# A change to a kernel

A Trainium2 kernel in raw Bass. Each change is traced through the code before it is run; then its result is given, and at the end why.

## The inputs

From the reference program:

~~~python
kernel_name = 'mk_adj_preln_d2_adj_r2_fe60d5'
~~~

The reference program's inputs, by name, type and shape:

~~~text
x: float32 [64, 128, 128]
adj: float32 [128, 128]
L0_gnn_W: float32 [128, 384]
L1_gnn_Wg0: float32 [128, 128]
L1_gnn_bg0: float32 [128]
L1_gnn_Wg1: float32 [128, 128]
L1_gnn_bg1: float32 [128]
L1_gnn_Wih: float32 [4, 512, 128]
L1_gnn_Whh: float32 [4, 512, 128]
L1_gnn_bih: float32 [4, 512]
L1_gnn_bhh: float32 [4, 512]
~~~

## The kernel

This version passes the check below. Parts that the changes do not touch are left out, as marked.

~~~python
from contextlib import ExitStack
import concourse.bass as bass
from concourse import mybir
F32 = mybir.dt.float32
F32R = mybir.dt.float32r
BF16 = mybir.dt.bfloat16
ALU = mybir.AluOpType
ACT = mybir.ActivationFunctionType
AX_X = mybir.AxisListType.X
ds = bass.ds
LN_EPS = 1e-5
MASKED = -1e30
BANK = 512
MAX_SKIP = 4
def gnn_block(
    nc: bass.Bass,
    x: bass.AP,
    adj: bass.AP,
    W_qkv: bass.AP,
    Wg0: bass.AP,
    bg0: bass.AP,
    Wg1: bass.AP,
# ... lines 23 to 28 left out
):
    B, N, D = x.shape
    P = 128
    assert N == P and D == P
    HEADS = 4
    HD = D // HEADS
    SCALE = float(HD) ** -0.5
    GB = BANK // N
    GROUPS = B // GB
    GT = GB * N
    GATES = 4
    SIDE = 4
    STAGES = []
    first = 0
    for p, cb in ((1, 4), (2, 8), (3, 8), (4, 16)):
        rounds = B // cb // SIDE
        STAGES.append((p, cb, rounds, first))
        first += rounds * SIDE * p
    ITEMS = first
    with ExitStack() as ctx:
        def sb(name, shape, dt=F32):
            return ctx.enter_context(nc.sbuf_tensor(name, shape, dt))
        def sem(name):
            return ctx.enter_context(nc.semaphore(name))
        X = sb("X", [P, B, D])
        H_hi = sb("H_hi", [P, B * N], F32R)
        H_lo = sb("H_lo", [P, B * N], F32R)
        W_hi = sb("W_hi", [P, 2, MAX_SKIP, GATES * P], F32R)
        W_lo = sb("W_lo", [P, 2, MAX_SKIP, GATES * P], F32R)
# ... lines 58 to 64 left out
        bg_rows = sb("bg_rows", [1, 2, D])
        bg_f = sb("bg_f", [1, 2, GB, D])
        bg_hi = sb("bg_hi", [1, 2, GB, D], F32R)
        bg_lo = sb("bg_lo", [1, 2, GB, D], F32R)
        ones_row = sb("ones_row", [1, P], F32R)
        ones_f = sb("ones_f", [1, P])
        bias_rows = sb("bias_rows", [2 * MAX_SKIP * GATES, P])
        bias_2 = sb("bias_2", [P, 2 * MAX_SKIP * GATES])
        bias = sb("bias", [P, MAX_SKIP * GATES])
# ... lines 74 to 80 left out
        released = sb("released", [P, 2])
        rmax = sb("rmax", [P, HEADS * GB])
        rec = sb("rec", [P, GB * HEADS])
        S_hi = sb("S_hi", [P, SIDE, BANK], F32R)
        S_lo = sb("S_lo", [P, SIDE, BANK], F32R)
        arena = sb("arena", [P, 21 * BANK + 2 * GB * HEADS])
        at = [0]
        def take(n):
            v = arena[:, at[0]:at[0] + n]
            at[0] += n
            return v
# ... lines 92 to 104 left out
        C = MAX_SKIP * GATES
        wst = [X[:, B - 2 * C:B - C, :], X[:, B - C:B, :]]
        EARLY = (B - 2 * C) // GB
        at[0] = 0
        sig_i = take(2 * BANK).rearrange("p (s n) -> p s n", s=2)
        tanh_g = take(2 * BANK).rearrange("p (s n) -> p s n", s=2)
        sig_f = take(2 * BANK).rearrange("p (s n) -> p s n", s=2)
        sig_o = take(SIDE * BANK).rearrange("p (s n) -> p s n", s=SIDE)
        cell = take(SIDE * BANK).rearrange("p (s n) -> p s n", s=SIDE)
        ig = take(2 * BANK).rearrange("p (s n) -> p s n", s=2)
        tanh_c = take(2 * BANK).rearrange("p (s n) -> p s n", s=2)
        h_f = take(2 * BANK).rearrange("p (s n) -> p s n", s=2)
        at[0] = 0
        h_out = take(2 * BANK).rearrange("p (s n) -> p s n", s=2)
        assert at[0] <= 21 * BANK
        ps = ctx.enter_context(nc.psum_tensor("ps", [P, 8, BANK], F32))
        psS = ps[:, 0:HEADS, :]
        psA = ps[:, 4, :]
        psB = ps[:, 5, :]
# ... lines 124 to 130 left out
        bg_copied = sem("bg_copied")
        bg_hi_ready = sem("bg_hi_ready")
        bg_ready = sem("bg_ready")
# ... lines 134 to 178 left out
        H_ready = sem("H_ready")
        gate_sums = sem("gate_sums")
        gate_acts = sem("gate_acts")
        ig_ready = sem("ig_ready")
        fc_ready = sem("fc_ready")
        cells = sem("cells")
        tanhs = sem("tanhs")
        h_f_ready = sem("h_f_ready")
        s_hi_ready = sem("s_hi_ready")
        steps = sem("steps")
        h_sum = sem("h_sum")
        hT_out = sem("hT_out")
        out_ready = sem("out_ready")
        out_stored = sem("out_stored")
        block = ctx.enter_context(nc.Block())
        def tokens(T, chunk, p, cb, t):
            v = T[:, ds(chunk * (cb * N), cb * N)].rearrange("k (b n) -> k b n", n=N)
            return v[:, :, 0:N // p * p].rearrange("k b (w q) -> k b w q", q=p)[:, :, :, t]
        def width(p, cb):
            return cb * (N // p)
        class Step:
            def __init__(self, k, at=None):
                at = k if at is None else at
                self.k, self.par, self.at = k, at % 2, at
                self.front, self.mid, self.back = at < GROUPS, 1 <= at <= GROUPS, 2 <= at
                self.next1, self.next2 = at + 1 < GROUPS, at + 2 < GROUPS
                self.prep = at == 1
        def pipeline(eng, iteration):
            iteration(Step(0))
            iteration(Step(1))
            iteration(Step(2))
            iteration(Step(3))
            with eng.Fori(0, (GROUPS - 6) // 2) as r:
                iteration(Step(r * 2 + 4, 4))
                iteration(Step(r * 2 + 5, 5))
            for k in range(GROUPS - 2, GROUPS + 2):
                iteration(Step(k))
        @block.sync
        def _(sp):
            def load(g):
                sp.dma_start(X[:, ds(g * GB, GB), :],
                             x[ds(g * GB, GB), :, :].rearrange("b n d -> n b d")).then_inc(x_loaded, 16)
            load(0)
            sp.dma_start(adj_sb[:], adj).then_inc(w_loaded, 16)
            sp.dma_start(bg_rows[:, 0, :], bg0.rearrange("(a n) -> a n", a=1)).then_inc(bg_loaded, 16)
            sp.dma_start(bg_rows[:, 1, :], bg1.rearrange("(a n) -> a n", a=1)).then_inc(bg_loaded, 16)
            sp.wait_ge(x_loaded, 16)
            load(1)
            sp.dma_start(wst[0], Wih.rearrange("p (c j) i -> j (p c) i", j=P)).then_inc(lstm_w_loaded, 16)
            sp.dma_start(wst[1], Whh.rearrange("p (c j) i -> j (p c) i", j=P)).then_inc(lstm_w_loaded, 16)
            with sp.Fori(2, EARLY) as g:
                sp.wait_ge(x_loaded, g * 16)
                load(g)
            sp.wait_ge(wT_done, 2 * MAX_SKIP)
            with sp.Fori(EARLY, GROUPS) as g:
                sp.wait_ge(x_loaded, g * 16)
                load(g)
            with sp.Fori(0, GROUPS) as g:
                sp.wait_ge(out_ready, g + 1)
                sp.dma_start(out[ds(g * GB, GB), :, :].rearrange("b n d -> n b d"),
                             X[:, ds(g * GB, GB), :]).then_inc(out_stored, 16)
            sp.wait_ge(out_stored, 16 * GROUPS)
        @block.gpsimd
        def _(pool):
            g_ = nc.gpsimd
            g_.memset(minus_half[:], -0.5)
            g_.memset(eps[:], LN_EPS)
            g_.memset(ident[:], 0.0)
            g_.memset(v_sb[:, :, :, :, HD:HD + 1], 1.0).then_inc(pool_chain, 1)
            pool.wait_ge(pool_chain, 1)
            g_.affine_select(out=ident[:], in_=ident[:], compare_op=ALU.not_equal, fill=1.0, base=0,
                             pattern=[[-1, P]], channel_multiplier=1).then_inc(pool_chain, 1)
            pool.wait_ge(pool_chain, 2)
            g_.tensor_copy(ident_bf[:], ident[:]).then_inc(consts, 1)
            def rsqrt(layer, g, var, ve, done):
                pool.wait_ge(var, g + 1)
                g_.tensor_tensor(veps[:, layer, :], mv[:, layer, :, 1], eps[:], ALU.add).then_inc(ve, 1)
                pool.wait_ge(ve, g + 1)
                g_.tensor_tensor(rstd[:, layer, :], veps[:, layer, :], minus_half[:], ALU.pow).then_inc(done, 1)
            rsqrt(0, 0, var1, veps1, rstd1)
            rsqrt(0, 1, var1, veps1, rstd1)
            def iteration(s):
                if s.next2:
                    rsqrt(0, s.k + 2, var1, veps1, rstd1)
                if s.mid:
                    rsqrt(1, s.k - 1, var2, veps2, rstd2)
            pipeline(pool, iteration)
            done = 0
            for p, cb, rounds, first in STAGES:
                n_cols = width(p, cb)
                if p == 1:
                    continue
                with pool.Fori(0, rounds) as r:
                    for t in range(1, p):
                        for c in range(SIDE):
                            n = r * (SIDE * p) + (first + t * SIDE + c)
                            pool.wait_ge(gate_acts, n * 4 + (8 + 2))
                            pool.wait_ge(cells, n + 1)
                            g_.tensor_tensor(ig[:, c % 2, 0:n_cols], sig_i[:, c % 2, 0:n_cols],
                                             tanh_g[:, c % 2, 0:n_cols], ALU.mult).then_inc(ig_ready, 1)
        @block.scalar
        def _(act):
# ... lines 281 to 286 left out
            def exp(s, half):
                act.wait_ge(shifted, s.k * 2 - 1 + half)
                part = prob[:, 2 * half * GT:2 * (half + 1) * GT]
                a_.activation(part, part, ACT.Exp, scale=SCALE).then_inc(exp_ready, 1)
            def read_probT(s, half):
                act.wait_ge(probT_done, s.k * 2 - 1 + half)
                a_.activation(probT[:, 2 * half:2 * half + 2, :], psS[:, 2 * half:2 * half + 2, :], ACT.Copy)\
                    .then_inc(probT_ready, 1)
# ... lines 295 to 340 left out
            act.wait_ge(x2_ready, GROUPS)
            a_.activation(sig_i[:, 0, 0:1], bias[:, 0:1], ACT.Sigmoid).then_inc(gate_acts, 8)
            for p, cb, rounds, first in STAGES:
                n_cols = width(p, cb)
                with act.Fori(0, rounds) as r:
                    def gates(t, c):
                        n = r * (SIDE * p) + (first + t * SIDE + c)
                        for j, (gate, func, to) in enumerate((
                                (0, ACT.Sigmoid, sig_i[:, c % 2, 0:n_cols]), (2, ACT.Tanh, tanh_g[:, c % 2, 0:n_cols]),
                                (1, ACT.Sigmoid, sig_f[:, c % 2, 0:n_cols]), (3, ACT.Sigmoid, sig_o[:, c, 0:n_cols]))):
                            if t == 0 and gate == 1:
                                continue
                            if j == 0:
                                act.wait_ge(cells, n + 1)
                            if j == 3:
                                act.wait_ge(h_f_ready, n + 1)
                            act.wait_ge(gate_sums, n * 4 + (j + 1))
                            a_.activation(to, ps[:, 4 * (c % 2) + j, 0:n_cols], func,
                                          bias=bias[:, GATES * (p - 1) + gate:GATES * (p - 1) + gate + 1])\
                                .then_inc(gate_acts, 2 if t == 0 and j == 1 else 1)
                    def tanh(t, c):
                        n = r * (SIDE * p) + (first + t * SIDE + c)
                        act.wait_ge(cells, n + (2 + 1))
                        act.wait_ge(h_f_ready, n + 3)
                        a_.activation(tanh_c[:, c % 2, 0:n_cols], cell[:, c, 0:n_cols], ACT.Tanh).then_inc(tanhs, 1)
                    order = [(t, c) for t in range(p) for c in range(SIDE)]
                    for m, item in enumerate(order):
                        gates(*item)
                        if m:
                            tanh(*order[m - 1])
                    tanh(*order[-1])
        @block.tensor
        def _(pe):
            mm = nc.tensor.matmul
            def transposed(to, src, n=GB):
                for b in range(n):
                    last = nc.tensor.transpose(to[:, b * P:(b + 1) * P], src[:, b, :], ident[:])
                return last
# ... lines 379 to 382 left out
            def graph_linear(layer, hT_in):
                bias_of = lambda part: part[:, layer, :, :].rearrange("a b d -> a (b d)")
                mm(psB, ones_row[:], bias_of(bg_hi), start=True, stop=False)
                mm(psB, ones_row[:], bias_of(bg_lo), start=False, stop=False)
                for b in range(GB):
                    l = mm(psB[:, b * D:(b + 1) * D], hT_in[:, b * N:(b + 1) * N], wg[:, layer, :],
                           start=False, stop=b == GB - 1)
                return l
            def graph_mix():
                for b in range(GB):
                    l = mm(psA[:, b * N:(b + 1) * N], y_sb[:, b, :], adjT[:], start=True, stop=True)
                return l
            def transpose_prob(s, half):
                pe.wait_ge(exp_ready, s.k * 2 - 1 + half)
                pv = prob.rearrange("p (h b n) -> p h b n", h=HEADS, b=GB)
                for h in (2 * half, 2 * half + 1):
                    l = transposed(psS[:, h, :], pv[:, h, :, :])
                l.then_inc(probT_done, 1)
            def attend(s, half):
                pe.wait_ge(probT_ready, s.k * 2 - 1 + half)
                for b in range(GB):
                    for h in (2 * half, 2 * half + 1):
                        o = (b % 2) * HEADS + h
                        l = mm(psO[:, b // 2, o * (HD + 1):(o + 1) * (HD + 1)], probT[:, h, b * N:(b + 1) * N],
                               v_sb[:, 1 - s.par, b, h, :], start=True, stop=True)
                return l
            def put_mask(heads):
                for h in heads:
                    mm(psS[:, h, :].rearrange("p (b n) -> p b n", n=N), ident_bf[:],
                       mask[:].unsqueeze(1).to_broadcast([P, GB, N]), start=True, stop=False)
# ... lines 413 to 487 left out
            for s, (p, cb, rounds, first) in enumerate(STAGES):
                n_cols = width(p, cb)
                if p == 1:
                    pe.wait_ge(H_ready, GROUPS)
                with pe.Fori(0, rounds) as r:
                    for t in range(p):
                        for c in range(SIDE):
                            n = r * (SIDE * p) + (first + t * SIDE + c)
                            chunk = r * SIDE + c
                            if t:
                                pe.wait_ge(steps, n - 3)
                            elif p > 1:
                                p0, cb0, rounds0, first0 = STAGES[s - 1]
                                ratio = cb // cb0
                                lastc = ratio * c + ratio - 1
                                whole, part = lastc // SIDE, lastc % SIDE
                                pe.wait_ge(steps, r * (ratio * SIDE * p0)
                                           + (first0 + whole * SIDE * p0 + (p0 - 1) * SIDE + part + 1))
                            x_hi, x_lo = tokens(H_hi, chunk, p, cb, t), tokens(H_lo, chunk, p, cb, t)
                            for j, gate in enumerate((0, 2, 1, 3)):
                                if t == 0 and gate == 1:
                                    continue
                                pe.wait_ge(gate_acts, n * 4 + (j + 1))
                                to = ps[:, 4 * (c % 2) + j, 0:n_cols]
                                to3 = to.rearrange("k (b w) -> k b w", b=cb)
                                wi = slice(gate * P, (gate + 1) * P)
                                terms = [(to3, W_hi[:, 0, p - 1, wi], x_hi), (to3, W_hi[:, 0, p - 1, wi], x_lo),
                                         (to3, W_lo[:, 0, p - 1, wi], x_hi)]
                                if t:
                                    s_hi, s_lo = S_hi[:, c, 0:n_cols], S_lo[:, c, 0:n_cols]
                                    terms += [(to, W_hi[:, 1, p - 1, wi], s_hi), (to, W_hi[:, 1, p - 1, wi], s_lo),
                                              (to, W_lo[:, 1, p - 1, wi], s_hi)]
                                for m, (o, w, v) in enumerate(terms):
                                    l = mm(o, w, v, start=m == 0, stop=m == len(terms) - 1)
                                l.then_inc(gate_sums, 2 if t == 0 and j == 1 else 1)
            with pe.Fori(0, GROUPS // 2) as r:
                for u in range(2):
                    pe.wait_ge(h_sum, r * 2 + (u + 1))
                    transposed(ps[:, u, :], h_out[:, u, :].rearrange("p (b n) -> p b n", b=GB)).then_inc(hT_out, 1)
        @block.vector
        def _(dve):
            v_ = nc.vector
            def moments(layer, g, stats_ready, var):
                for b in range(GB):
                    l = v_.bn_stats(stats[:, layer, b, :], X[:, ds(g * GB + b, 1), :].rearrange("p a d -> p (a d)"))
                l.then_inc(stats_ready, 1)
                dve.wait_ge(stats_ready, g + 1)
                v_.memset(pause[:], 0.0)
                for b in range(GB):
                    l = v_.bn_aggr(mv[:, layer, b, :], stats[:, layer, b, :])
                l.then_inc(var, 1)
            def normalize(layer, g, to, rstd_ready, ready):
                dve.wait_ge(rstd_ready, g + 1)
                for b in range(GB):
                    l = v_.tensor_scalar(to[:, b, :], X[:, ds(g * GB + b, 1), :].rearrange("p a d -> p (a d)"),
                                         mv[:, layer, b, 0:1], rstd[:, layer, b:b + 1], ALU.subtract, ALU.mult)
                l.then_inc(ready, 1)
# ... lines 545 to 551 left out
            v_.memset(ones_f[:], 1.0).then_inc(bg_copied, 1)
# ... lines 553 to 559 left out
            v_.tensor_copy(bg_f[:], bg_rows[:].unsqueeze(2).to_broadcast([1, 2, GB, D])).then_inc(bg_copied, 1)
            dve.wait_ge(bg_copied, 2)
            v_.tensor_copy(ones_row[:], ones_f[:])
            v_.tensor_copy(bg_hi[:], bg_f[:]).then_inc(bg_hi_ready, 1)
            dve.wait_ge(bg_hi_ready, 1)
            v_.tensor_tensor(bg_lo[:], bg_f[:], bg_hi[:].bitcast(F32), ALU.subtract).then_inc(bg_ready, 1)
# ... lines 566 to 568 left out
            def shift(s, half):
                part = slice(2 * half * GB, 2 * (half + 1) * GB)
                v_.tensor_reduce(rmax[:, part], s3[:, part, :], AX_X, ALU.max).then_inc(max_ready, 1)
                dve.wait_ge(max_ready, s.k * 2 - 1 + half)
                v_.tensor_tensor(prob.rearrange("p (c n) -> p c n", n=N)[:, part, :], s3[:, part, :],
                                 rmax[:, part].unsqueeze(2).to_broadcast([P, 2 * GB, N]), ALU.subtract)\
                    .then_inc(shifted, 1)
# ... lines 576 to 613 left out
            v_.memset(released[:, 1:2], 0.0).then_inc(h_f_ready, 4)
            later = 0
            for p, cb, rounds, first in STAGES:
                n_cols = width(p, cb)
                with dve.Fori(0, rounds) as r:
                    def cell_part(t, c):
                        n = r * (SIDE * p) + (first + t * SIDE + c)
                        dve.wait_ge(gate_acts, n * 4 + (8 + 2 if t == 0 else 8 + 3))
                        if t == 0:
                            v_.tensor_tensor(cell[:, c, 0:n_cols], sig_i[:, c % 2, 0:n_cols],
                                             tanh_g[:, c % 2, 0:n_cols], ALU.mult).then_inc(cells, 1)
                            return
                        m = r * (SIDE * (p - 1)) + (later + (t - 1) * SIDE + c + 1)
                        v_.tensor_tensor(cell[:, c, 0:n_cols], sig_f[:, c % 2, 0:n_cols],
                                         cell[:, c, 0:n_cols], ALU.mult).then_inc(fc_ready, 1)
                        dve.wait_ge(fc_ready, m)
                        dve.wait_ge(ig_ready, m)
                        v_.tensor_tensor(cell[:, c, 0:n_cols], cell[:, c, 0:n_cols],
                                         ig[:, c % 2, 0:n_cols], ALU.add).then_inc(cells, 1)
                    def state_part(t, c):
                        n = r * (SIDE * p) + (first + t * SIDE + c)
                        chunk = r * SIDE + c
                        dve.wait_ge(gate_acts, n * 4 + (8 + 4))
                        dve.wait_ge(tanhs, n + 1)
                        if t == p - 1:
                            hi, lo = tokens(H_hi, chunk, p, cb, t), tokens(H_lo, chunk, p, cb, t)
                        else:
                            hi, lo = S_hi[:, c, 0:n_cols], S_lo[:, c, 0:n_cols]
                        h = h_f[:, c % 2, 0:n_cols]
                        v_.tensor_tensor(h, sig_o[:, c, 0:n_cols], tanh_c[:, c % 2, 0:n_cols], ALU.mult)\
                            .then_inc(h_f_ready, 1)
                        if t == p - 1:
                            h = h.rearrange("k (b w) -> k b w", b=cb)
                        dve.wait_ge(h_f_ready, n + (4 + 1))
                        v_.tensor_copy(hi, h).then_inc(s_hi_ready, 1)
                        dve.wait_ge(s_hi_ready, n + 1)
                        v_.tensor_tensor(lo, h, hi.bitcast(F32), ALU.subtract).then_inc(steps, 1)
                    order = [(t, c) for t in range(p) for c in range(SIDE)]
                    for m, item in enumerate(order):
                        cell_part(*item)
                        if m:
                            state_part(*order[m - 1])
                    state_part(*order[-1])
                later += rounds * SIDE * (p - 1)
            dve.wait_ge(steps, ITEMS)
            def h_whole(g, u):
                v_.tensor_tensor(h_out[:, u, :], H_hi[:, ds(g * GT, GT)].bitcast(F32),
                                 H_lo[:, ds(g * GT, GT)].bitcast(F32), ALU.add).then_inc(h_sum, 1)
            with dve.Fori(0, GROUPS // 2) as r:
                for u in range(2):
                    h_whole(r * 2 + u, u)
                for u in range(2):
                    g = r * 2 + u
                    dve.wait_ge(hT_out, g + 1)
                    xg = X[:, ds(g * GB, GB), :]
                    v_.tensor_tensor(xg, xg, ps[:, u, :].rearrange("p (b d) -> p b d", b=GB), ALU.add)\
                        .then_inc(out_ready, 1)
_INS = ['x', 'adj', 'L0_gnn_W', 'L1_gnn_Wg0', 'L1_gnn_bg0', 'L1_gnn_Wg1', 'L1_gnn_bg1', 'L1_gnn_Wih', 'L1_gnn_Whh',
        'L1_gnn_bih', 'L1_gnn_bhh']
def kernel(**inputs):
    import numpy as _np
    import concourse.bacc as _bacc
    from concourse import mybir as _mybir
    from concourse.bass_utils import run_bass_kernel_spmd as _run
    nc = _bacc.Bacc("TRN2", target_bir_lowering=False, num_devices=1)
    arrays, args = {}, []
    for name in _INS:
        a = _np.ascontiguousarray(inputs[name])
        arrays[f"in_{name}_dram"] = a
        args.append(nc.dram_tensor(f"in_{name}_dram", a.shape, _mybir.dt.from_np(a.dtype), kind="ExternalInput").ap())
    shape = inputs['x'].shape
    args.append(nc.dram_tensor("out_0_dram", shape, _mybir.dt.float32, kind="ExternalOutput").ap())
    gnn_block(nc, *args)
    r = _run(nc, [arrays], core_ids=[0])
    return r.results[0]["out_0_dram"]
~~~

## The check

Each version is built for the chip and then run in the instruction-level simulator with its race detector on. The run must end, and the outputs must be finite and agree with the reference within bounds. A version can fail by a data race, a semaphore race, a deadlock, NaN or inf, wrong values, a read of memory that it has not written, or a refusal by the build. The simulator fills memory that was never written with NaN and refuses most reads of bytes that still belong to an earlier tile.

## Change 1, to the kernel above

~~~diff
--- before.py
+++ after.py
@@ -37,14 +37,93 @@
     GROUPS = B // GB
     GT = GB * N
     GATES = 4
-    SIDE = 4
-    STAGES = []
-    first = 0
-    for p, cb in ((1, 4), (2, 8), (3, 8), (4, 16)):
-        rounds = B // cb // SIDE
-        STAGES.append((p, cb, rounds, first))
-        first += rounds * SIDE * p
-    ITEMS = first
+    BATCHES = {1: 4, 2: 8, 3: 8, 4: 16}
+    CHUNKS = {p: B // cb for p, cb in BATCHES.items()}
+    LOOPED = {1: 7, 2: 3, 3: 2, 4: 0}
+    SLOTS = {1: 2, 2: 4, 3: 6, 4: 4}
+    def slots_of(p, t, chunk):
+        if p in (2, 3):
+            return 2 * t + (t + chunk) % 2, 2 * (t - 1) + (t - 1 + chunk) % 2
+        return chunk % SLOTS[p], chunk % SLOTS[p]
+    OUT = "out"
+    def width(p):
+        return BATCHES[p] * (N // p)
+    class Item:
+        def __init__(self, p, t, chunk, n, par, buf, slots, later, steps, needs, ahead):
+            self.needs, self.ahead = needs, ahead
+            self.p, self.t, self.chunk, self.n = p, t, chunk, n
+            self.par = par
+            self.buf = buf
+            self.slots = slots
+            self.later, self.steps = later, steps
+        def moved(self, rounds, items):
+            later = sum(1 for i in items if i.t != 0)
+            return Item(self.p, self.t, self.chunk + rounds * 2, self.n + rounds * len(items), self.par, self.buf, self.slots,
+                        self.later + rounds * later, self.steps + rounds * len(items),
+                        self.needs + rounds * self.ahead, self.ahead)
+    segments = []
+    number = 0
+    later_steps = steps_before = 0
+    done_at = {}
+    def made(p, t, chunk):
+        nonlocal number, later_steps, steps_before
+        if t == OUT:
+            needs = 0
+        elif t:
+            needs = done_at[p, t - 1, chunk]
+        elif p > 1:
+            ratio = BATCHES[p] // BATCHES[p - 1]
+            needs = done_at[p - 1, p - 2, ratio * chunk + ratio - 1]
+        else:
+            needs = 0
+        it = Item(p, t, chunk, number, number % 2, steps_before % 2, t != OUT and slots_of(p, t, chunk), later_steps, steps_before, needs, 0)
+        if t != OUT:
+            done_at[p, t, chunk] = steps_before + 1
+        number += 1
+        later_steps += t not in (0, OUT)
+        steps_before += t != OUT
+        return it
+    def straight(p, t, chunk):
+        segments.append((1, [made(p, t, chunk)]))
+    for p in range(1, MAX_SKIP + 1):
+        d, last_diagonal = 0, CHUNKS[p] + p - 2
+        while d <= last_diagonal:
+            if LOOPED[p] and d == CHUNKS[p] - 2 * LOOPED[p]:
+                here = [(t, d + e - t) for e in range(2) for t in range(p)]
+                assert len(here) % 2 == 0
+                rounds = [[made(p, t, c + 2 * r) for t, c in here] for r in range(LOOPED[p])]
+                for m, it in enumerate(rounds[0]):
+                    it.ahead = rounds[1][m].needs - it.needs
+                    assert all(it.needs + r * it.ahead >= rounds[r][m].needs for r in range(LOOPED[p]))
+                    assert all(it.needs + r * it.ahead < rounds[r][m].steps for r in range(LOOPED[p]))
+                segments.append((LOOPED[p], rounds[0]))
+                d += 2 * LOOPED[p]
+                continue
+            for t in range(p):
+                if 0 <= d - t < CHUNKS[p]:
+                    straight(p, t, d - t)
+            if p == MAX_SKIP and CHUNKS[p] <= d < last_diagonal:
+                straight(p, OUT, d - CHUNKS[p])
+            d += 1
+    for chunk in range(CHUNKS[MAX_SKIP] - 2, CHUNKS[MAX_SKIP]):
+        straight(MAX_SKIP, OUT, chunk)
+    def walk(eng, visit):
+        prev = None
+        for rounds, items in segments:
+            if rounds == 1:
+                for it in items:
+                    visit(it, prev)
+                    prev = it
+                continue
+            assert prev.p == items[-1].p and prev.t == items[-1].t and prev.n + 1 == items[0].n
+            with eng.Fori(0, rounds) as r:
+                back = items[-1].moved(-1, items).moved(r, items)
+                for it in items:
+                    it = it.moved(r, items)
+                    visit(it, back)
+                    back = it
+            prev = items[-1].moved(rounds - 1, items)
+        visit(None, prev)
     with ExitStack() as ctx:
         def sb(name, shape, dt=F32):
             return ctx.enter_context(nc.sbuf_tensor(name, shape, dt))
@@ -63,9 +142,8 @@
         wqkv = sb("wqkv", [P, 3 * D])
         wg = sb("wg", [P, 2, D])
         bg_rows = sb("bg_rows", [1, 2, D])
-        bg_f = sb("bg_f", [1, 2, GB, D])
-        bg_hi = sb("bg_hi", [1, 2, GB, D], F32R)
-        bg_lo = sb("bg_lo", [1, 2, GB, D], F32R)
+        bg_hi = sb("bg_hi", [1, 2, D], F32R)
+        bg_lo = sb("bg_lo", [1, 2, D], F32R)
         ones_row = sb("ones_row", [1, P], F32R)
         ones_f = sb("ones_f", [1, P])
         bias_rows = sb("bias_rows", [2 * MAX_SKIP * GATES, P])
@@ -81,9 +159,10 @@
         released = sb("released", [P, 2])
         rmax = sb("rmax", [P, HEADS * GB])
         rec = sb("rec", [P, GB * HEADS])
-        S_hi = sb("S_hi", [P, SIDE, BANK], F32R)
-        S_lo = sb("S_lo", [P, SIDE, BANK], F32R)
-        arena = sb("arena", [P, 21 * BANK + 2 * GB * HEADS])
+        STATE = max(SLOTS[p] * width(p) for p in range(1, MAX_SKIP + 1))
+        S_hi = sb("S_hi", [P, STATE], F32R)
+        S_lo = sb("S_lo", [P, STATE], F32R)
+        arena = sb("arena", [P, 18 * BANK + STATE])
         at = [0]
         def take(n):
             v = arena[:, at[0]:at[0] + n]
@@ -106,17 +185,11 @@
         wst = [X[:, B - 2 * C:B - C, :], X[:, B - C:B, :]]
         EARLY = (B - 2 * C) // GB
         at[0] = 0
-        sig_i = take(2 * BANK).rearrange("p (s n) -> p s n", s=2)
-        tanh_g = take(2 * BANK).rearrange("p (s n) -> p s n", s=2)
-        sig_f = take(2 * BANK).rearrange("p (s n) -> p s n", s=2)
-        sig_o = take(SIDE * BANK).rearrange("p (s n) -> p s n", s=SIDE)
-        cell = take(SIDE * BANK).rearrange("p (s n) -> p s n", s=SIDE)
-        ig = take(2 * BANK).rearrange("p (s n) -> p s n", s=2)
-        tanh_c = take(2 * BANK).rearrange("p (s n) -> p s n", s=2)
-        h_f = take(2 * BANK).rearrange("p (s n) -> p s n", s=2)
-        at[0] = 0
-        h_out = take(2 * BANK).rearrange("p (s n) -> p s n", s=2)
-        assert at[0] <= 21 * BANK
+        pair = lambda: take(2 * BANK).rearrange("p (s n) -> p s n", s=2)
+        sig_i, tanh_g, sig_f, sig_o, ig, tanh_c, h_f = (pair() for _ in range(7))
+        cell = take(STATE)
+        h_out = take(4 * BANK).rearrange("p (s n) -> p s n", s=4)
+        assert at[0] <= 18 * BANK + STATE
         ps = ctx.enter_context(nc.psum_tensor("ps", [P, 8, BANK], F32))
         psS = ps[:, 0:HEADS, :]
         psA = ps[:, 4, :]
@@ -128,7 +201,7 @@
         w_loaded = sem("w_loaded")
         lstm_w_loaded = sem("lstm_w_loaded")
         bg_loaded = sem("bg_loaded")
-        bg_copied = sem("bg_copied")
+        ones_set = sem("ones_set")
         bg_hi_ready = sem("bg_hi_ready")
         bg_ready = sem("bg_ready")
         consts = sem("consts")
@@ -187,15 +260,18 @@
         s_hi_ready = sem("s_hi_ready")
         steps = sem("steps")
         h_sum = sem("h_sum")
-        hT_out = sem("hT_out")
+        x_added = sem("x_added")
         out_ready = sem("out_ready")
         out_stored = sem("out_stored")
         block = ctx.enter_context(nc.Block())
-        def tokens(T, chunk, p, cb, t):
-            v = T[:, ds(chunk * (cb * N), cb * N)].rearrange("k (b n) -> k b n", n=N)
-            return v[:, :, 0:N // p * p].rearrange("k b (w q) -> k b w q", q=p)[:, :, :, t]
-        def width(p, cb):
-            return cb * (N // p)
+        def tokens(T, it):
+            p, size = it.p, BATCHES[it.p] * N
+            v = T[:, ds(it.chunk * size, size)].rearrange("k (b n) -> k b n", n=N)
+            return v[:, :, 0:N // p * p].rearrange("k b (w q) -> k b w q", q=p)[:, :, :, it.t]
+        def slot(T, it, before=0):
+            w = width(it.p)
+            return T[:, it.slots[before] * w:(it.slots[before] + 1) * w]
+        OUT_GROUPS = BATCHES[MAX_SKIP] // GB
         class Step:
             def __init__(self, k, at=None):
                 at = k if at is None else at
@@ -233,10 +309,15 @@
             with sp.Fori(EARLY, GROUPS) as g:
                 sp.wait_ge(x_loaded, g * 16)
                 load(g)
-            with sp.Fori(0, GROUPS) as g:
-                sp.wait_ge(out_ready, g + 1)
+            def store(g):
                 sp.dma_start(out[ds(g * GB, GB), :, :].rearrange("b n d -> n b d"),
                              X[:, ds(g * GB, GB), :]).then_inc(out_stored, 16)
+            with sp.Fori(0, GROUPS - OUT_GROUPS) as g:
+                sp.wait_ge(x_added, g + 1)
+                store(g)
+            with sp.Fori(0, OUT_GROUPS) as g:
+                sp.wait_ge(out_ready, g + 1)
+                store(g + (GROUPS - OUT_GROUPS))
             sp.wait_ge(out_stored, 16 * GROUPS)
         @block.gpsimd
         def _(pool):
@@ -263,19 +344,21 @@
                 if s.mid:
                     rsqrt(1, s.k - 1, var2, veps2, rstd2)
             pipeline(pool, iteration)
-            done = 0
-            for p, cb, rounds, first in STAGES:
-                n_cols = width(p, cb)
-                if p == 1:
-                    continue
-                with pool.Fori(0, rounds) as r:
-                    for t in range(1, p):
-                        for c in range(SIDE):
-                            n = r * (SIDE * p) + (first + t * SIDE + c)
-                            pool.wait_ge(gate_acts, n * 4 + (8 + 2))
-                            pool.wait_ge(cells, n + 1)
-                            g_.tensor_tensor(ig[:, c % 2, 0:n_cols], sig_i[:, c % 2, 0:n_cols],
-                                             tanh_g[:, c % 2, 0:n_cols], ALU.mult).then_inc(ig_ready, 1)
+            def visit(it, prev):
+                if it and it.t == OUT and it.chunk < CHUNKS[MAX_SKIP] - 1:
+                    for j in range(OUT_GROUPS):
+                        g = it.chunk * OUT_GROUPS + j
+                        pool.wait_ge(gate_acts, it.n * 4 + (8 + j + 1))
+                        xg = X[:, g * GB:(g + 1) * GB, :]
+                        g_.tensor_tensor(xg, xg, h_out[:, j, :].rearrange("p (b d) -> p b d", b=GB), ALU.add)\
+                            .then_inc(x_added, 1)
+                elif it and it.t != 0 and it.t != OUT:
+                    w = width(it.p)
+                    pool.wait_ge(gate_acts, it.n * 4 + (8 + 2))
+                    pool.wait_ge(cells, it.steps + 1)
+                    g_.tensor_tensor(ig[:, it.buf, 0:w], sig_i[:, it.buf, 0:w], tanh_g[:, it.buf, 0:w], ALU.mult)\
+                        .then_inc(ig_ready, 1)
+            walk(pool, visit)
         @block.scalar
         def _(act):
             a_ = nc.scalar
@@ -340,35 +423,33 @@
             act.wait_ge(att_read, GROUPS)
             act.wait_ge(x2_ready, GROUPS)
             a_.activation(sig_i[:, 0, 0:1], bias[:, 0:1], ACT.Sigmoid).then_inc(gate_acts, 8)
-            for p, cb, rounds, first in STAGES:
-                n_cols = width(p, cb)
-                with act.Fori(0, rounds) as r:
-                    def gates(t, c):
-                        n = r * (SIDE * p) + (first + t * SIDE + c)
-                        for j, (gate, func, to) in enumerate((
-                                (0, ACT.Sigmoid, sig_i[:, c % 2, 0:n_cols]), (2, ACT.Tanh, tanh_g[:, c % 2, 0:n_cols]),
-                                (1, ACT.Sigmoid, sig_f[:, c % 2, 0:n_cols]), (3, ACT.Sigmoid, sig_o[:, c, 0:n_cols]))):
-                            if t == 0 and gate == 1:
-                                continue
-                            if j == 0:
-                                act.wait_ge(cells, n + 1)
-                            if j == 3:
-                                act.wait_ge(h_f_ready, n + 1)
-                            act.wait_ge(gate_sums, n * 4 + (j + 1))
-                            a_.activation(to, ps[:, 4 * (c % 2) + j, 0:n_cols], func,
-                                          bias=bias[:, GATES * (p - 1) + gate:GATES * (p - 1) + gate + 1])\
-                                .then_inc(gate_acts, 2 if t == 0 and j == 1 else 1)
-                    def tanh(t, c):
-                        n = r * (SIDE * p) + (first + t * SIDE + c)
-                        act.wait_ge(cells, n + (2 + 1))
-                        act.wait_ge(h_f_ready, n + 3)
-                        a_.activation(tanh_c[:, c % 2, 0:n_cols], cell[:, c, 0:n_cols], ACT.Tanh).then_inc(tanhs, 1)
-                    order = [(t, c) for t in range(p) for c in range(SIDE)]
-                    for m, item in enumerate(order):
-                        gates(*item)
-                        if m:
-                            tanh(*order[m - 1])
-                    tanh(*order[-1])
+            def gates(it):
+                w = width(it.p)
+                for j, (gate, func, to) in enumerate(((0, ACT.Sigmoid, sig_i), (2, ACT.Tanh, tanh_g),
+                                                      (1, ACT.Sigmoid, sig_f), (3, ACT.Sigmoid, sig_o))):
+                    if it.t == 0 and gate == 1:
+                        continue
+                    if j == 0:
+                        act.wait_ge(cells, it.steps + 1)
+                    if j == 3:
+                        act.wait_ge(h_f_ready, it.steps + 1)
+                    act.wait_ge(gate_sums, it.n * 4 + (j + 1))
+                    col = GATES * (it.p - 1) + gate
+                    a_.activation(to[:, it.buf, 0:w], ps[:, 4 * it.par + j, 0:w], func, bias=bias[:, col:col + 1])\
+                        .then_inc(gate_acts, 2 if it.t == 0 and j == 1 else 1)
+            def visit(it, prev):
+                if it and it.t != OUT:
+                    gates(it)
+                if prev and prev.t != OUT:
+                    w = width(prev.p)
+                    act.wait_ge(cells, prev.steps + (2 + 1))
+                    act.wait_ge(h_f_ready, prev.steps + 1)
+                    a_.activation(tanh_c[:, prev.buf, 0:w], slot(cell, prev), ACT.Tanh).then_inc(tanhs, 1)
+                if it and it.t == OUT and it.chunk < CHUNKS[MAX_SKIP] - 1:
+                    for j in range(OUT_GROUPS):
+                        act.wait_ge(gate_sums, it.n * 4 + (j + 1))
+                        a_.activation(h_out[:, j, :], ps[:, 4 * it.par + j, :], ACT.Copy).then_inc(gate_acts, 1)
+            walk(act, visit)
         @block.tensor
         def _(pe):
             mm = nc.tensor.matmul
@@ -381,9 +462,10 @@
             nc.tensor.transpose(ps[:, 0, 0:P], adj_sb[:], ident[:])
             nc.tensor.transpose(ps[:, 0, P:P + 2 * C], bias_rows[:], ident[0:2 * C, 0:2 * C]).then_inc(adjT_done, 1)
             def graph_linear(layer, hT_in):
-                bias_of = lambda part: part[:, layer, :, :].rearrange("a b d -> a (b d)")
-                mm(psB, ones_row[:], bias_of(bg_hi), start=True, stop=False)
-                mm(psB, ones_row[:], bias_of(bg_lo), start=False, stop=False)
+                psB3 = psB.rearrange("p (b d) -> p b d", d=D)
+                for part in (bg_hi, bg_lo):
+                    mm(psB3, ones_row[:], part[:, layer, :].unsqueeze(1).to_broadcast([1, GB, D]),
+                       start=part is bg_hi, stop=False)
                 for b in range(GB):
                     l = mm(psB[:, b * D:(b + 1) * D], hT_in[:, b * N:(b + 1) * N], wg[:, layer, :],
                            start=False, stop=b == GB - 1)
@@ -485,45 +567,39 @@
                                    kT[h * HD:(h + 1) * HD, b * N:(b + 1) * N], start=False, stop=b == GB - 1)
                     l.then_inc(scores_done, 1)
             pipeline(pe, iteration)
-            for s, (p, cb, rounds, first) in enumerate(STAGES):
-                n_cols = width(p, cb)
-                if p == 1:
-                    pe.wait_ge(H_ready, GROUPS)
-                with pe.Fori(0, rounds) as r:
-                    for t in range(p):
-                        for c in range(SIDE):
-                            n = r * (SIDE * p) + (first + t * SIDE + c)
-                            chunk = r * SIDE + c
-                            if t:
-                                pe.wait_ge(steps, n - 3)
-                            elif p > 1:
-                                p0, cb0, rounds0, first0 = STAGES[s - 1]
-                                ratio = cb // cb0
-                                lastc = ratio * c + ratio - 1
-                                whole, part = lastc // SIDE, lastc % SIDE
-                                pe.wait_ge(steps, r * (ratio * SIDE * p0)
-                                           + (first0 + whole * SIDE * p0 + (p0 - 1) * SIDE + part + 1))
-                            x_hi, x_lo = tokens(H_hi, chunk, p, cb, t), tokens(H_lo, chunk, p, cb, t)
-                            for j, gate in enumerate((0, 2, 1, 3)):
-                                if t == 0 and gate == 1:
-                                    continue
-                                pe.wait_ge(gate_acts, n * 4 + (j + 1))
-                                to = ps[:, 4 * (c % 2) + j, 0:n_cols]
-                                to3 = to.rearrange("k (b w) -> k b w", b=cb)
-                                wi = slice(gate * P, (gate + 1) * P)
-                                terms = [(to3, W_hi[:, 0, p - 1, wi], x_hi), (to3, W_hi[:, 0, p - 1, wi], x_lo),
-                                         (to3, W_lo[:, 0, p - 1, wi], x_hi)]
-                                if t:
-                                    s_hi, s_lo = S_hi[:, c, 0:n_cols], S_lo[:, c, 0:n_cols]
-                                    terms += [(to, W_hi[:, 1, p - 1, wi], s_hi), (to, W_hi[:, 1, p - 1, wi], s_lo),
-                                              (to, W_lo[:, 1, p - 1, wi], s_hi)]
-                                for m, (o, w, v) in enumerate(terms):
-                                    l = mm(o, w, v, start=m == 0, stop=m == len(terms) - 1)
-                                l.then_inc(gate_sums, 2 if t == 0 and j == 1 else 1)
-            with pe.Fori(0, GROUPS // 2) as r:
-                for u in range(2):
-                    pe.wait_ge(h_sum, r * 2 + (u + 1))
-                    transposed(ps[:, u, :], h_out[:, u, :].rearrange("p (b n) -> p b n", b=GB)).then_inc(hT_out, 1)
+            def visit(it, prev):
+                if it is None:
+                    return
+                if it.t == OUT:
+                    for j in range(OUT_GROUPS):
+                        pe.wait_ge(gate_acts, it.n * 4 + (j + 1))
+                        pe.wait_ge(h_sum, it.chunk * OUT_GROUPS + (j + 1))
+                        transposed(ps[:, 4 * it.par + j, :], h_out[:, j, :].rearrange("p (b n) -> p b n", b=GB))\
+                            .then_inc(gate_sums, 1)
+                    return
+                w = width(it.p)
+                if it.p == 1:
+                    pe.wait_ge(H_ready, it.chunk + 1)
+                else:
+                    pe.wait_ge(steps, it.needs)
+                x_hi, x_lo = tokens(H_hi, it), tokens(H_lo, it)
+                for j, gate in enumerate((0, 2, 1, 3)):
+                    if it.t == 0 and gate == 1:
+                        continue
+                    pe.wait_ge(gate_acts, it.n * 4 + (j + 1))
+                    to = ps[:, 4 * it.par + j, 0:w]
+                    to3 = to.rearrange("k (b w) -> k b w", b=BATCHES[it.p])
+                    wx = slice(gate * P, (gate + 1) * P)
+                    terms = [(to3, W_hi[:, 0, it.p - 1, wx], x_hi), (to3, W_hi[:, 0, it.p - 1, wx], x_lo),
+                             (to3, W_lo[:, 0, it.p - 1, wx], x_hi)]
+                    if it.t:
+                        s_hi, s_lo = slot(S_hi, it, before=1), slot(S_lo, it, before=1)
+                        terms += [(to, W_hi[:, 1, it.p - 1, wx], s_hi), (to, W_hi[:, 1, it.p - 1, wx], s_lo),
+                                  (to, W_lo[:, 1, it.p - 1, wx], s_hi)]
+                    for m, (o, wt, v) in enumerate(terms):
+                        l = mm(o, wt, v, start=m == 0, stop=m == len(terms) - 1)
+                    l.then_inc(gate_sums, 2 if it.t == 0 and j == 1 else 1)
+            walk(pe, visit)
         @block.vector
         def _(dve):
             v_ = nc.vector
@@ -549,7 +625,7 @@
             moments(0, 1, stats1, var1)
             dve.wait_ge(xnT_done, 1)
             normalize(0, 1, xn, rstd1, xn_ready)
-            v_.memset(ones_f[:], 1.0).then_inc(bg_copied, 1)
+            v_.memset(ones_f[:], 1.0).then_inc(ones_set, 1)
             dve.wait_ge(adjT_done, 1)
             v_.tensor_scalar(mask[:], adj_sb[:], 0.0, MASKED, ALU.is_equal, ALU.mult)
             v_.tensor_copy(adjT[:], ps[:, 0, 0:P])
@@ -557,12 +633,11 @@
             dve.wait_ge(prep_done, 1)
             v_.tensor_tensor(bias[:], bias_2[:, 0:C], bias_2[:, C:2 * C], ALU.add)
             dve.wait_ge(bg_loaded, 32)
-            v_.tensor_copy(bg_f[:], bg_rows[:].unsqueeze(2).to_broadcast([1, 2, GB, D])).then_inc(bg_copied, 1)
-            dve.wait_ge(bg_copied, 2)
+            dve.wait_ge(ones_set, 1)
             v_.tensor_copy(ones_row[:], ones_f[:])
-            v_.tensor_copy(bg_hi[:], bg_f[:]).then_inc(bg_hi_ready, 1)
+            v_.tensor_copy(bg_hi[:], bg_rows[:]).then_inc(bg_hi_ready, 1)
             dve.wait_ge(bg_hi_ready, 1)
-            v_.tensor_tensor(bg_lo[:], bg_f[:], bg_hi[:].bitcast(F32), ALU.subtract).then_inc(bg_ready, 1)
+            v_.tensor_tensor(bg_lo[:], bg_rows[:], bg_hi[:].bitcast(F32), ALU.subtract).then_inc(bg_ready, 1)
             s3 = psS.rearrange("p h (b n) -> p (h b) n", n=N)
             o4 = psO[:, :, 0:2 * HEADS * (HD + 1)].rearrange("p a (c d) -> p a c d", d=HD + 1)
             r3 = rec[:].rearrange("p (a c) -> p a c", a=2)
@@ -611,63 +686,57 @@
             pipeline(dve, iteration)
             dve.wait_ge(gate_acts, 8)
             v_.memset(released[:, 0:1], 0.0).then_inc(cells, 2)
-            v_.memset(released[:, 1:2], 0.0).then_inc(h_f_ready, 4)
-            later = 0
-            for p, cb, rounds, first in STAGES:
-                n_cols = width(p, cb)
-                with dve.Fori(0, rounds) as r:
-                    def cell_part(t, c):
-                        n = r * (SIDE * p) + (first + t * SIDE + c)
-                        dve.wait_ge(gate_acts, n * 4 + (8 + 2 if t == 0 else 8 + 3))
-                        if t == 0:
-                            v_.tensor_tensor(cell[:, c, 0:n_cols], sig_i[:, c % 2, 0:n_cols],
-                                             tanh_g[:, c % 2, 0:n_cols], ALU.mult).then_inc(cells, 1)
-                            return
-                        m = r * (SIDE * (p - 1)) + (later + (t - 1) * SIDE + c + 1)
-                        v_.tensor_tensor(cell[:, c, 0:n_cols], sig_f[:, c % 2, 0:n_cols],
-                                         cell[:, c, 0:n_cols], ALU.mult).then_inc(fc_ready, 1)
-                        dve.wait_ge(fc_ready, m)
-                        dve.wait_ge(ig_ready, m)
-                        v_.tensor_tensor(cell[:, c, 0:n_cols], cell[:, c, 0:n_cols],
-                                         ig[:, c % 2, 0:n_cols], ALU.add).then_inc(cells, 1)
-                    def state_part(t, c):
-                        n = r * (SIDE * p) + (first + t * SIDE + c)
-                        chunk = r * SIDE + c
-                        dve.wait_ge(gate_acts, n * 4 + (8 + 4))
-                        dve.wait_ge(tanhs, n + 1)
-                        if t == p - 1:
-                            hi, lo = tokens(H_hi, chunk, p, cb, t), tokens(H_lo, chunk, p, cb, t)
-                        else:
-                            hi, lo = S_hi[:, c, 0:n_cols], S_lo[:, c, 0:n_cols]
-                        h = h_f[:, c % 2, 0:n_cols]
-                        v_.tensor_tensor(h, sig_o[:, c, 0:n_cols], tanh_c[:, c % 2, 0:n_cols], ALU.mult)\
-                            .then_inc(h_f_ready, 1)
-                        if t == p - 1:
-                            h = h.rearrange("k (b w) -> k b w", b=cb)
-                        dve.wait_ge(h_f_ready, n + (4 + 1))
-                        v_.tensor_copy(hi, h).then_inc(s_hi_ready, 1)
-                        dve.wait_ge(s_hi_ready, n + 1)
-                        v_.tensor_tensor(lo, h, hi.bitcast(F32), ALU.subtract).then_inc(steps, 1)
-                    order = [(t, c) for t in range(p) for c in range(SIDE)]
-                    for m, item in enumerate(order):
-                        cell_part(*item)
-                        if m:
-                            state_part(*order[m - 1])
-                    state_part(*order[-1])
-                later += rounds * SIDE * (p - 1)
-            dve.wait_ge(steps, ITEMS)
-            def h_whole(g, u):
-                v_.tensor_tensor(h_out[:, u, :], H_hi[:, ds(g * GT, GT)].bitcast(F32),
-                                 H_lo[:, ds(g * GT, GT)].bitcast(F32), ALU.add).then_inc(h_sum, 1)
-            with dve.Fori(0, GROUPS // 2) as r:
-                for u in range(2):
-                    h_whole(r * 2 + u, u)
-                for u in range(2):
-                    g = r * 2 + u
-                    dve.wait_ge(hT_out, g + 1)
-                    xg = X[:, ds(g * GB, GB), :]
-                    v_.tensor_tensor(xg, xg, ps[:, u, :].rearrange("p (b d) -> p b d", b=GB), ALU.add)\
-                        .then_inc(out_ready, 1)
+            v_.memset(released[:, 1:2], 0.0).then_inc(h_f_ready, 2)
+            def cell_part(it):
+                w = width(it.p)
+                c = slot(cell, it)
+                dve.wait_ge(gate_acts, it.n * 4 + (8 + 2 if it.t == 0 else 8 + 3))
+                if it.t == 0:
+                    v_.tensor_tensor(c, sig_i[:, it.buf, 0:w], tanh_g[:, it.buf, 0:w], ALU.mult).then_inc(cells, 1)
+                    return
+                v_.tensor_tensor(c, sig_f[:, it.buf, 0:w], slot(cell, it, before=1), ALU.mult).then_inc(fc_ready, 1)
+                dve.wait_ge(fc_ready, it.later + 1)
+                dve.wait_ge(ig_ready, it.later + 1)
+                v_.tensor_tensor(c, c, ig[:, it.buf, 0:w], ALU.add).then_inc(cells, 1)
+            def state_part(it):
+                w = width(it.p)
+                h = h_f[:, it.buf, 0:w]
+                dve.wait_ge(gate_acts, it.n * 4 + (8 + 4))
+                dve.wait_ge(tanhs, it.steps + 1)
+                v_.tensor_tensor(h, sig_o[:, it.buf, 0:w], tanh_c[:, it.buf, 0:w], ALU.mult).then_inc(h_f_ready, 1)
+                if it.t == it.p - 1:
+                    hi, lo = tokens(H_hi, it), tokens(H_lo, it)
+                    h = h.rearrange("k (b w) -> k b w", b=BATCHES[it.p])
+                else:
+                    hi, lo = slot(S_hi, it), slot(S_lo, it)
+                dve.wait_ge(h_f_ready, it.steps + (2 + 1))
+                v_.tensor_scalar(hi, h, 1.0, None, ALU.mult).then_inc(s_hi_ready, 1)
+                dve.wait_ge(s_hi_ready, it.steps + 1)
+                v_.tensor_tensor(lo, h, hi.bitcast(F32), ALU.subtract).then_inc(steps, 1)
+            def whole(it):
+                dve.wait_ge(steps, it.steps + 1)
+                for j in range(OUT_GROUPS):
+                    g = it.chunk * OUT_GROUPS + j
+                    if it.chunk:
+                        dve.wait_ge(x_added, g - OUT_GROUPS + 1)
+                    at_ = slice(g * GT, (g + 1) * GT)
+                    v_.tensor_tensor(h_out[:, j, :], H_hi[:, at_].bitcast(F32), H_lo[:, at_].bitcast(F32), ALU.add)\
+                        .then_inc(h_sum, 1)
+            def visit(it, prev):
+                if it and it.t != OUT:
+                    cell_part(it)
+                if prev and prev.t != OUT:
+                    state_part(prev)
+                    if prev.p == MAX_SKIP and prev.t == prev.p - 1:
+                        whole(prev)
+                if it and it.t == OUT and it.chunk == CHUNKS[MAX_SKIP] - 1:
+                    for j in range(OUT_GROUPS):
+                        g = it.chunk * OUT_GROUPS + j
+                        dve.wait_ge(gate_sums, it.n * 4 + (j + 1))
+                        xg = X[:, g * GB:(g + 1) * GB, :]
+                        v_.tensor_tensor(xg, xg, ps[:, 4 * it.par + j, :].rearrange("p (b d) -> p b d", b=GB), ALU.add)\
+                            .then_inc(out_ready, 1)
+            walk(dve, visit)
 _INS = ['x', 'adj', 'L0_gnn_W', 'L1_gnn_Wg0', 'L1_gnn_bg0', 'L1_gnn_Wg1', 'L1_gnn_bg1', 'L1_gnn_Wih', 'L1_gnn_Whh',
         'L1_gnn_bih', 'L1_gnn_bhh']
 def kernel(**inputs):
~~~

### Trace

1. The hunks in order.
 - Constants: STAGES and SIDE go; BATCHES, CHUNKS, SLOTS, Item, segments and `walk` come.
 - `bg_f` goes; `bg_hi` and `bg_lo` shrink to [1,2,D].
 - S_hi, S_lo and cell become flat STATE columns; the arena is 18 banks plus STATE; h_out has 4 slots of its own.
 - Semaphores: ones_set replaces bg_copied, x_added replaces hT_out.
 - sync: 12 groups stored on x_added, 4 on out_ready.
 - gpsimd: OUT adds into X, and ig by `buf`.
 - scalar: gates and tanh by item, plus h_out copies.
 - tensor: broadcast bias, `visit`, and `H_ready` waited as `it.chunk + 1`.
 - vector: bias split, h_f_ready seed 2, cell/state/whole.

2. Sizes. X, H_hi and H_lo at B=128 would take 192 KiB, W_hi and W_lo another 32 KiB, and the old stages need B to be a multiple of 64, so B=64 and GROUPS=16. CHUNKS = 16, 8, 8, 4. STATE = max(1024, 2048, 6*336=2016, 2048) = 2048. The arena goes from 10784 to 11264 words (+1920 bytes), while the bg tiles give back 4096+6144 bytes. The takes total 14*512+2048+4*512 = 11264, so the assertion holds.

3. Do the segments build? p=1: d=0,1 straight, then 7 rounds from d=2. p=2: d=0,1, then 3 rounds from d=2 over (0,2),(1,1),(0,3),(1,2), then (1,7). p=3: 9 straight items, 2 rounds from d=4, then d=8,9. Each loop's predecessor has the t of `items[-1]`. Loop lengths are 2, 4 and 6, so par and buf repeat, and chunk moves by 2, so slot parity repeats. In p=2, (0,2) needs 6, then 10 and 14: `ahead` 4. (1,1) needs 18, then 22 and 26. For p=3, (0,5) needs 29 and (0,7) needs 32; two rounds with ahead 3 fit.

4. Can DVE wait on its own later work? It runs `cell_part(it)` before `state_part(prev)`, so `needs` must stay below `it.steps`. Straight cases: p=2 (1,0) needs 17 at steps 18; (1,7) needs 30 at 31; p=3 (2,7) needs (1,7), two items back; p=4 (1,0) needs (0,0), two back; (3,3) needs (2,3), with (3,2) between. All are below.

5. Slots. The p=2 and p=3 pair (t, chunk) writes `2*t+(t+chunk)%2`, and the next t reads exactly that through `before=1`. May `cell_part(it)` overwrite what tanh(prev) reads? p=2 last is slot 2 (columns 1024-1535) against p=3 slot 0 (0-335); p=3 last is slot 5 (1680-2015) against p=4 slot 0 (0-511). In p=4 neighbours have different chunks. Older tanh reads are covered by `dve.wait_ge(tanhs, ...)`. An S write waits gate_acts of its item, which follows every earlier matmul read, since matmuls complete in order.

6. Double buffers. cells starts at 2, so `cells >= steps+1` means item steps-2 is consumed: sig_i, tanh_g, sig_f and ig are free. h_f_ready starts at 2, so the same value frees sig_o, and `prev.steps+1` frees tanh_c. The vector wait `steps+(2+1)` includes its own h. Each item, OUT included, adds 4 to gate_sums; gate_acts matches except for the last OUT, after which nothing waits on it.

7. OUT items. Order at the end: (3,1), OUT0, (2,3), (3,2), OUT1, (3,3), OUT2, OUT3. At OUT0 DVE does state(3,1), then `whole` for chunk 1, waiting x_added 1..4. PE has h_sum 1..4 from chunk 0, ScalarE copies after tanh(3,1), and GpSimd adds, so it moves. The last `whole` waits 9..12, supplied by OUT2. h_out's copy follows its transpose by gate_sums, and its refill follows x_added. GpSimd reads only SBUF, as the Trainium skill's PSUM page requires. sync sees 12 and then 4 counts.

8. Bias. `bg_lo` reads bg_rows after bg_loaded 32 and bg_hi after its own semaphore; ones_f is waited through ones_set. The moving operand [1,GB,D] with a zero step has the form that `mask` already uses. This closes on `dve.wait_ge(bg_hi_ready, 1)`.

9. GpSimd now gets a p=1 loop with no instruction in its body. Nothing in it waits or counts, so no value changes; the Trainium skill does not say whether a build minds.

10. The join between phases. Before: `pe.wait_ge(H_ready, GROUPS)`, so all 16 groups of H were finished before any LSTM matmul. Now item 0 waits H_ready 1 and item 1 waits H_ready 2. Item 0 has par 0 and writes banks 0, 1, 3; item 1 has par 1 and writes banks 4, 5, 7. Bank 4 is `psA`, where graph_mix puts its product for each group. Is the last reader of psA, the one that makes H for group 15, done before item 1's first matmul?

11. Item 1, j=0 waits `gate_acts >= 5`. ScalarE adds 8 after its pipeline, att_read 16 and x2_ready 16. x2_ready concerns the residual before the second norm, so it precedes group 15's graph_linear, graph_mix and H. PE order places item 1 after graph_mix(15), not after its reader. The `released` memset, which follows the whole DVE pipeline, raises cells and h_f_ready, and PE waits on neither. ScalarE's gates do wait for cells, so arena writes are covered; bank 4 is not.

12. Who reads psA is partly left out: iteration. What is printed narrows it: GpSimd's iteration is complete and does only rsqrt, so the two-tensor subtraction for H_lo belongs to VectorE. If it reads psA directly, group 15's read has no edge among the printed lines to item 1's write of bank 4. If ScalarE first copies psA to SBUF inside its own pipeline, gate_acts orders it. ScalarE's explicit wait on x2_ready 16 after its pipeline hints that its last work does not already imply that count, though it may be redundant.

13. Reads of H itself: chunk c at p=1 is group c, so `it.chunk + 1` matches, and the first in-place write of H tokens follows that item's matmuls. H data is ordered; only the bank reuse is open.

14. Weighing. Schedule, slots, counts and the OUT tail close. The one remaining fault is the weakened H_ready wait, which also protected psA in bank 4; a VectorE read of group 15 there would be unordered with item 1's matmul, a PSUM conflict the race detector reports ahead of any value. It depends on an unseen reader, so the forecast leans to a data race with real doubt. If it passes, the riskiest access is item 1's write of bank 4, closed by ScalarE's `then_inc(gate_acts, 8)`.

Verdict before the run: it fails with a data race (chance of passing: 47 in 100).

### Result

The version passed the check.

## Why change 1 passed

A near version failed with a data race:

~~~text
RaceCondition: Single-core race (core 0)
WRITE(arena) without proper synchronization with prior op READ(arena) which is DVE instruction #873, but this WRITE is only synchronized with DVE instructions through #870.
Prior Instruction I-5118 : DVE TensorTensor wait:S[tanhs]>=69 out=[dt.float32@arena_set+6144:[[11264, 128], [1, 512]]] in=[dt.float32@arena_set+3072:[[11264, 128], [1, 512]], dt.float32@arena_set+5120:[[11264, 128], [1, 512]]] op=AluOpType.mult  update:S[h_f_ready]++1
[cut]
~~~

From that version to this one:

~~~diff
--- before.py
+++ after.py
@@ -50,13 +50,14 @@
         return BATCHES[p] * (N // p)
     class Item:
-        def __init__(self, p, t, chunk, n, par, slots, later, steps, needs, ahead):
+        def __init__(self, p, t, chunk, n, par, buf, slots, later, steps, needs, ahead):
             self.needs, self.ahead = needs, ahead
             self.p, self.t, self.chunk, self.n = p, t, chunk, n
             self.par = par
+            self.buf = buf
             self.slots = slots
             self.later, self.steps = later, steps
         def moved(self, rounds, items):
             later = sum(1 for i in items if i.t != 0)
-            return Item(self.p, self.t, self.chunk + rounds * 2, self.n + rounds * len(items), self.par, self.slots,
+            return Item(self.p, self.t, self.chunk + rounds * 2, self.n + rounds * len(items), self.par, self.buf, self.slots,
                         self.later + rounds * later, self.steps + rounds * len(items),
                         self.needs + rounds * self.ahead, self.ahead)
@@ -76,5 +77,5 @@
         else:
             needs = 0
-        it = Item(p, t, chunk, number, number % 2, t != OUT and slots_of(p, t, chunk), later_steps, steps_before, needs, 0)
+        it = Item(p, t, chunk, number, number % 2, steps_before % 2, t != OUT and slots_of(p, t, chunk), later_steps, steps_before, needs, 0)
         if t != OUT:
             done_at[p, t, chunk] = steps_before + 1
@@ -356,5 +357,5 @@
                     pool.wait_ge(gate_acts, it.n * 4 + (8 + 2))
                     pool.wait_ge(cells, it.steps + 1)
-                    g_.tensor_tensor(ig[:, it.par, 0:w], sig_i[:, it.par, 0:w], tanh_g[:, it.par, 0:w], ALU.mult)\
+                    g_.tensor_tensor(ig[:, it.buf, 0:w], sig_i[:, it.buf, 0:w], tanh_g[:, it.buf, 0:w], ALU.mult)\
                         .then_inc(ig_ready, 1)
             walk(pool, visit)
@@ -435,5 +436,5 @@
                     act.wait_ge(gate_sums, it.n * 4 + (j + 1))
                     col = GATES * (it.p - 1) + gate
-                    a_.activation(to[:, it.par, 0:w], ps[:, 4 * it.par + j, 0:w], func, bias=bias[:, col:col + 1])\
+                    a_.activation(to[:, it.buf, 0:w], ps[:, 4 * it.par + j, 0:w], func, bias=bias[:, col:col + 1])\
                         .then_inc(gate_acts, 2 if it.t == 0 and j == 1 else 1)
             def visit(it, prev):
@@ -444,5 +445,5 @@
                     act.wait_ge(cells, prev.steps + (2 + 1))
                     act.wait_ge(h_f_ready, prev.steps + 1)
-                    a_.activation(tanh_c[:, prev.par, 0:w], slot(cell, prev), ACT.Tanh).then_inc(tanhs, 1)
+                    a_.activation(tanh_c[:, prev.buf, 0:w], slot(cell, prev), ACT.Tanh).then_inc(tanhs, 1)
                 if it and it.t == OUT and it.chunk < CHUNKS[MAX_SKIP] - 1:
                     for j in range(OUT_GROUPS):
@@ -692,16 +693,16 @@
                 dve.wait_ge(gate_acts, it.n * 4 + (8 + 2 if it.t == 0 else 8 + 3))
                 if it.t == 0:
-                    v_.tensor_tensor(c, sig_i[:, it.par, 0:w], tanh_g[:, it.par, 0:w], ALU.mult).then_inc(cells, 1)
+                    v_.tensor_tensor(c, sig_i[:, it.buf, 0:w], tanh_g[:, it.buf, 0:w], ALU.mult).then_inc(cells, 1)
                     return
-                v_.tensor_tensor(c, sig_f[:, it.par, 0:w], slot(cell, it, before=1), ALU.mult).then_inc(fc_ready, 1)
+                v_.tensor_tensor(c, sig_f[:, it.buf, 0:w], slot(cell, it, before=1), ALU.mult).then_inc(fc_ready, 1)
                 dve.wait_ge(fc_ready, it.later + 1)
                 dve.wait_ge(ig_ready, it.later + 1)
-                v_.tensor_tensor(c, c, ig[:, it.par, 0:w], ALU.add).then_inc(cells, 1)
+                v_.tensor_tensor(c, c, ig[:, it.buf, 0:w], ALU.add).then_inc(cells, 1)
             def state_part(it):
                 w = width(it.p)
-                h = h_f[:, it.par, 0:w]
+                h = h_f[:, it.buf, 0:w]
                 dve.wait_ge(gate_acts, it.n * 4 + (8 + 4))
                 dve.wait_ge(tanhs, it.steps + 1)
-                v_.tensor_tensor(h, sig_o[:, it.par, 0:w], tanh_c[:, it.par, 0:w], ALU.mult).then_inc(h_f_ready, 1)
+                v_.tensor_tensor(h, sig_o[:, it.buf, 0:w], tanh_c[:, it.buf, 0:w], ALU.mult).then_inc(h_f_ready, 1)
                 if it.t == it.p - 1:
                     hi, lo = tokens(H_hi, it), tokens(H_lo, it)
~~~

The easiest place to break is the tail of `p=4`, where an OUT item falls between two LSTM items. OUT raises `number` but not `steps_before`. The waits that free SBUF buffers count steps: `act.wait_ge(h_f_ready, it.steps + 1)` covers items only through steps-2.

Item (3,1) has n 68 and steps 68, OUT0 has n 69, and (2,3) has n 70 and steps 69. With `par`, (3,1) and (2,3) both take buffer 0. The message's product waits `tanhs` >= 69, so it is (3,1). Its inputs at 3072 and 5120 are `sig_o` and `tanh_c`, buffer 0.

For (2,3) the `h_f_ready` wait is 70. Less the seed of 2, that covers 68 products, through steps 67, so the product of (3,1) is outside it. The racing write is cut; it is likely the `sig_o` activation of (2,3). Its `tanh_c` activation has the same `h_f_ready` threshold but also waits `cells` >= 72, which VectorE reaches only after the product of (3,1), so that write is ordered.

In this version `steps_before % 2` gives `buf` 0 and 1 to the two items, so a wait for steps-2 frees exactly the buffer reused. `par` stays for PSUM, where OUT also takes banks and `gate_sums` and `gate_acts` count by n. The rule comes from the code's counts; the message confirms the missing order.

On a chip. No chip run of this version is shown, and a pass in the simulator leaves that open.

The trace in hindsight. Steps 11 and 14 went wrong. Step 11 ends "bank 4 is not" covered, stated flatly although no printed line shows an unordered reader. Step 12 only poses a conditional, and names the ScalarE alternative too. It says "so the two-tensor subtraction for H_lo belongs to VectorE. If it reads psA directly". The engine that subtracts need not be the one that reads PSUM, and no printed line gives VectorE an unordered read of `psA`. Step 14 turned that conditional into the forecast. Step 11 had already found the printed edge: item 1 needs `gate_acts` 5, and the single `then_inc(gate_acts, 8)` comes after ScalarE's whole pipeline. The missing `H_ready` 16 proved only that one edge was gone, not that no other path remained. The clean run reports no conflict there; the path itself is not shown by a printed line.

Step 6 gives the right reach, "item steps-2 is consumed", but never tests it where n and steps part. Trying (3,1), OUT0, (2,3) would have shown why `buf` exists and which index closes the riskiest reuse. The space sums, the `needs` values, the slots and the OUT counts recount correctly.

To carry over. When items that skip a buffer are inserted into a double-buffered walk, check that each buffer's parity comes from the same counter as the wait that frees it, across the first inserted item. A dropped wait is a data race only once a concrete conflicting access and the absence of every other ordering path are established.
